# A change to a kernel

A Trainium2 kernel in Tile for eight cores. Each change is traced through the code before it is run; then its result is given, and at the end why.

## The inputs

From the reference program:

~~~python
kernel_name = 'mk_cond_resid_d2_seqx_r4_b4075b'
~~~

The reference program's inputs, by name, type and shape, before any split over the cores:

~~~text
x: bfloat16 [64, 64, 256]
cond_1024: bfloat16 [64, 256]
L0_cond_weight: bfloat16 [512, 512]
L0_cond_bias: bfloat16 [512]
L1_cond_gate_w: bfloat16 [768, 4]
L1_cond_gate_b: bfloat16 [4]
L1_cond_time_w: bfloat16 [256, 8]
L1_cond_time_b: bfloat16 [8]
L1_cond_ew1: bfloat16 [4, 256, 1024]
L1_cond_eb1: bfloat16 [4, 1024]
L1_cond_ew2: bfloat16 [4, 1024, 256]
L1_cond_eb2: bfloat16 [4, 256]
L1_cond_sw1: bfloat16 [256, 1024]
L1_cond_sb1: bfloat16 [1024]
L1_cond_sw2: bfloat16 [1024, 256]
L1_cond_sb2: bfloat16 [256]
~~~

## The kernel

This version passes the check below.

~~~python
import numpy as np
from contextlib import ExitStack
import concourse.bass as bass
from concourse import mybir
from concourse.libnrt import PhysicalAddress
from concourse.replica_groups import get_dma_mask_from_physical, logical_to_physical_core_id
BF = mybir.dt.bfloat16
F32 = mybir.dt.float32
ALU = mybir.AluOpType
ACT = mybir.ActivationFunctionType
ENG = mybir.EngineType
AX = mybir.AxisListType
TB = 8
T = 64
U = 256
E = 4
HEAD = 21
GROUPS = [(0, 6), (6, 13), (13, 21), (21, 28), (28, 35), (35, 42), (42, 50), (50, 57), (57, 64)]
COL = 0.513
WINDOW = 632.0
MM = 27.0
W1 = {4: 2, 0: 6, 1: 9, 3: 13, 2: 17}
W2 = {4: 4, 0: 8, 1: 11, 3: 15, 2: 19}
BLOCKS = [(0, 16), (16, 32), (32, 48), (48, 57), (57, 64)]
def live(g):
    t0, t1 = GROUPS[g]
    drop = (2,) if t1 <= HEAD else (1,) if t0 >= HEAD and t1 <= 2 * HEAD else ()
    return [e for e in (0, 1, 3, 2) if e not in drop]
def input_shard_spec():
    ax = ("core_a", "core_b", "hbm")
    return {"x": (ax, None, None), "cond_1024": (ax, None)}
def kernel(tc, ins, outs):
    nc = tc.nc
    out = outs[0]
    ng = len(GROUPS)
    with ExitStack() as es:
        cp = es.enter_context(tc.sbuf_pool(name="const", bufs=1))
        wk = es.enter_context(tc.sbuf_pool(name="work", bufs=2))
        x = ins["x"]
        xtok = cp.tile([128, 4, U], BF, name="xtok")
        w0 = cp.tile([128, 4, 512], BF, name="w0")
        w0d = ins["L0_cond_weight"][:, :].rearrange("(k p) n -> p k n", p=128)
        h0 = cp.tile([TB, U], BF, name="h0")
        brow = cp.tile([128, 512], BF, name="brow")
        rows = cp.tile([128, 128], BF, name="rows")
        def load_x(g, eng):
            eng.dma_start(out=xtok[:, g, :], in_=x[:, 16 * g:16 * g + 16, :].rearrange("b t u -> t b u"))
        nc.sync.dma_start(out=w0[:, 2:4, :], in_=w0d[:, 2:4, :])
        nc.scalar.dma_start(out=w0[:, 0:2, :], in_=w0d[:, 0:2, :])
        load_x(0, nc.sync)
        nc.scalar.dma_start(out=h0[:], in_=ins["cond_1024"][:, :])
        nc.vector.memset(brow[:], 0.0)
        nc.vector.memset(brow[0:1, 0:256], 1.0)
        nc.scalar.dma_start(out=brow[1:2, :], in_=ins["L0_cond_bias"][None, :])
        nc.scalar.preload_act_table_set("gelu_apprx_tanh_and_others")
        ident = cp.tile([128, 128], BF, name="ident")
        warm = cp.tile([128, 512], BF, name="warm")
        nc.gpsimd.memset(warm[:], 0.0)
        nc.gpsimd.memset(ident[:], 1.0)
        nc.gpsimd.affine_select(out=ident[:], in_=ident[:], compare_op=ALU.is_equal, fill=0.0, base=0,
                                pattern=[[-1, 128]], channel_multiplier=1)
        ones = cp.tile([128, 128], BF, name="ones")
        nc.gpsimd.memset(ones[:], 1.0)
        D0 = [[cp.tile([128, 8, 4], F32, name=f"d0_{q}{i}") for i in range(2)] for q in range(2)]
        for q in range(2):
            for i in range(2):
                nc.gpsimd.memset(D0[q][i][:, :, 0], 0.0)
                nc.gpsimd.memset(D0[q][i][:, :, 1], -1.0)
                nc.gpsimd.memset(D0[q][i][:, :, 3], 1.0)
        for g in range(1, 4):
            load_x(g, nc.sync)
        nc.vector.memset(rows[:], 0.0)
        w1 = [cp.tile([128, 2, 1024], BF, name=f"w1_{e}") for e in range(5)]
        w2 = [cp.tile([128, 8, U], BF, name=f"w2_{e}") for e in range(5)]
        for e in (4, 0, 1, 3, 2):
            a, b = (ins["L1_cond_sw1"][:, :], ins["L1_cond_sw2"][:, :]) if e == 4 else (ins["L1_cond_ew1"][e, :, :], ins["L1_cond_ew2"][e, :, :])
            nc.sync.dma_start(out=w1[e][:], in_=a.rearrange("(k p) n -> p k n", p=128))
            nc.sync.dma_start(out=w2[e][:], in_=b.rearrange("(k p) n -> p k n", p=128))
        rx = [cp.tile([64, u1 - u0, U], BF, name=f"rx{b}") for b, (u0, u1) in enumerate(BLOCKS)]
        nc.gpsimd.dma_start(out=rows[0:32, :], in_=ins["L1_cond_eb1"][:, :].rearrange("e (c p) -> (e c) p", p=128))
        nc.gpsimd.dma_start(out=rows[32:40, :], in_=ins["L1_cond_sb1"][:].rearrange("(c p) -> c p", p=128))
        nc.gpsimd.dma_start(out=rows[40:48, :], in_=ins["L1_cond_eb2"][:, :].rearrange("e (c p) -> (e c) p", p=128))
        nc.gpsimd.dma_start(out=rows[48:50, :], in_=ins["L1_cond_sb2"][:].rearrange("(c p) -> c p", p=128))
        gw = cp.tile([128, 6, E], BF, name="gw")
        nc.gpsimd.dma_start(out=gw[:], in_=ins["L1_cond_gate_w"][:, :].rearrange("(a p) e -> p a e", p=128))
        tw = cp.tile([128, 2, 8], BF, name="tw")
        nc.gpsimd.dma_start(out=tw[:], in_=ins["L1_cond_time_w"][:, :].rearrange("(k p) e -> p k e", p=128))
        gb = cp.tile([128, 12], BF, name="gb")[96:104]
        nc.gpsimd.dma_start(out=gb[:, 0:4], in_=ins["L1_cond_gate_b"][None, :].broadcast_to([TB, 4]))
        nc.gpsimd.dma_start(out=gb[:, 4:12], in_=ins["L1_cond_time_b"][None, :].broadcast_to([TB, 8]))
        GT = cp.tile([128, 4, 2, E], BF, name="GT")
        gs = cp.tile([128, 6, E], F32, name="gs")
        nc.gpsimd.tensor_scalar(out=gs[:, 0:2, :], in0=gw[:, 0:2, :], scalar1=1.0 / 64, scalar2=None, op0=ALU.mult)
        nc.gpsimd.tensor_scalar(out=gs[:, 2:6, :], in0=gw[:, 2:6, :], scalar1=1.0 / 43, scalar2=None, op0=ALU.mult)
        nc.gpsimd.tensor_tensor(out=GT[:, 0], in0=gs[:, 0:2, :], in1=gs[:, 2:4, :], op=ALU.add)
        nc.gpsimd.tensor_tensor(out=GT[:, 1], in0=gs[:, 0:2, :], in1=gs[:, 4:6, :], op=ALU.add)
        nc.gpsimd.tensor_tensor(out=gs[:, 0:2, :], in0=gs[:, 0:2, :], in1=gs[:, 2:4, :], op=ALU.add)
        nc.gpsimd.tensor_tensor(out=GT[:, 2], in0=gs[:, 0:2, :], in1=gs[:, 4:6, :], op=ALU.add)
        nc.gpsimd.tensor_scalar(out=GT[:, 3], in0=GT[:, 2], scalar1=0.5, scalar2=None, op0=ALU.mult)
        for b in range(len(BLOCKS)):
            nc.gpsimd.tensor_copy(rx[b][:, 0, 0:4], GT[0:64, 3, 0, :])
        xT = cp.tile([128, 2, T * TB], BF, name="xT")
        hT0 = cp.tile([128, 2, TB], BF, name="hT0")
        H0 = cp.tile([128, 2, TB], BF, name="H0")
        rowsT = cp.tile([128, 50], F32, name="rowsT")
        D1 = [cp.tile([128, 16, 4], F32, name=f"d1_{i}") for i in range(2)]
        hist = cp.tile([128, T, 16, 4], BF, name="hist")
        x1T = cp.tile([128, 2, T * TB], BF, name="x1T")
        base = cp.tile([128, 2, T * TB], BF, name="base")
        ysb = [cp.tile([128, 2, T * TB], BF, name=f"y{e}") for e in range(E)]
        prod = [cp.tile([128, 2, T * TB], BF, name=f"pr{e}") for e in range(E)]
        mine = [cp.tile([128, U], BF, name=f"mine{b}") for b in range(len(BLOCKS))]
        S = cp.tile([128, 96 + 5 * 16], BF, name="S")
        nc.gpsimd.memset(S[:], 0.0)
        nc.gpsimd.memset(prod[2][:, :, 0:HEAD * TB], 0.0)
        nc.gpsimd.memset(prod[1][:, :, HEAD * TB:2 * HEAD * TB], 0.0)
        pR = es.enter_context(tc.psum_pool(name="pR", bufs=1))
        R = [[pR.tile([128, T, TB], F32, name=f"R{j}{q}") for q in range(2)] for j in range(2)]
        banks = [pR.tile([128, 512], F32, name=f"bank{i}") for i in range(4)]
        idle = list(range(4))
        act_q, dve_q, pe_q, pre_q, l1_q, l2_q = [], [], [], [], [], []
        def take(shape):
            i = idle.pop(0)
            n = int(np.prod(shape))
            v = banks[i][:, 0:n]
            return i, v if len(shape) == 1 else v.rearrange("p (a b) -> p a b", a=shape[0])
        clock = [0]
        def xpose(g, cut):
            bk, p = take([2, 128])
            for k in range(2):
                nc.tensor.matmul(p[:, k, :], lhsT=xtok[:, g, k * 128:(k + 1) * 128], rhs=ident[:], start=True, stop=True)
            def copy(c0, c1):
                nc.vector.tensor_copy(xT[:, :, g * 128 + c0:g * 128 + c1], p[:, :, c0:c1])
                if c1 == 128:
                    idle.append(bk)
                    have[g] = clock[0]
            for c0, c1 in zip((0,) + cut, cut + (128,)):
                dve_q.append((200.0, lambda c0=c0, c1=c1: copy(c0, c1)))
        def pre(j, q, t0, t1, first):
            o = R[j][q][:, t0:t1, :]
            col = slice(j * 256 + q * 128, j * 256 + q * 128 + 128)
            res = []
            for i, (lhsT, rhs) in enumerate(((w0[:, 0, col], xT[:, 0, t0 * TB:t1 * TB]), (w0[:, 1, col], xT[:, 1, t0 * TB:t1 * TB]),
                                             (brow[:, col], ones[:, 0:(t1 - t0) * TB]))):
                res.append(((t1 - t0) * TB / 2.4 + 3, lambda: have.get(t0 // 16, 99) < clock[0],
                            lambda i=i, lhsT=lhsT, rhs=rhs: nc.tensor.matmul(o, lhsT=lhsT, rhs=rhs, start=first and i == 0, stop=False, skip_group_check=True)))
            return res
        have = {}
        always = lambda: True
        free = lambda: len(idle) > 0
        def keep_warm(n):
            for _ in range(n):
                nc.tensor.matmul(banks[idle[0]][:], lhsT=warm[:, 0:128], rhs=warm[:], start=True, stop=True)
        with tc.manual_schedule(engines={ENG.PE, ENG.DVE}):
            keep_warm(8)
            nc.vector.tensor_scalar(out=w0[:, 2:4, :], in0=w0[:, 2:4, :], scalar1=0.5, scalar2=None, op0=ALU.mult)
            xpose(0, (64,))
            hb0, p = take([2, TB])
            for k in range(2):
                nc.tensor.matmul(p[:, k, :], lhsT=h0[:, k * 128:(k + 1) * 128], rhs=ident[0:TB, 0:TB], start=True, stop=True)
            keep_warm(1)
            dve_q.pop(0)[1]()
            nc.vector.tensor_scalar(out=H0[:], in0=p, scalar1=2.0, scalar2=None, op0=ALU.mult)
            nc.vector.tensor_copy(D1[0][:, :, 1:3], p.rearrange("p k b -> p (k b)")[:, :, None].to_broadcast([128, 16, 2]))
            dve_q.append((80.0, lambda: (nc.vector.tensor_copy(hT0[:], p), idle.append(hb0))))
            hflat = hT0[:].rearrange("p k b -> p (k b)")
            for q in range(2):
                for j in range(2):
                    for _, _, go in pre(j, q, 0, 8, True):
                        go()
        def ffn(g):
            t0, t1 = GROUPS[g]
            s = slice(t0 * TB, t1 * TB)
            n = (t1 - t0) * TB
            cpb = 4
            mm = max(25.0, n * COL)
            blocks = [b for b, (u0, u1) in enumerate(BLOCKS) if u0 < t1 and t0 < u1]
            hs, p1, p2, done, last = {}, {}, {}, {}, {}
            by_dve = {}
            on_dve = lambda e, c: by_dve.get((e, c // cpb))
            def bias(e, c):
                def go():
                    if c % cpb == 0:
                        if tail:
                            by_dve[e, c // cpb] = not gate and len(l1_q) > 20 and clk["DVE"] < clk["PE"] + 300.0
                        else:
                            by_dve[e, c // cpb] = sum(i[0] for i in dve_q) < 190 and clock[0] < T - 2
                        p1[e] = take([cpb, n])
                    if c == 0:
                        hs[e] = wk.tile([128, 8, 104], BF, name="hs", bufs=10)
                        done[e] = []
                        last[e] = 0
                    if on_dve(e, c):
                        return 0.0
                    r0 = e * 8 + c
                    nc.tensor.matmul(p1[e][1][:, c % cpb:c % cpb + 2, :], lhsT=rows[:], rhs=ident[:, r0:r0 + 2, None].to_broadcast([128, 2, n]),
                                     start=(c % cpb == 0), stop=False, skip_group_check=True)
                return (2 * n * COL, lambda: c % cpb or (len(idle) > 1 and clock[0] >= W1[e]), go,
                        lambda: 0.0 if c % cpb else free_at.get(idle[0], 0.0) if len(idle) > 1 else None)
            def l1(e, c, k):
                def go():
                    nc.tensor.matmul(p1[e][1][:, c % cpb, :], lhsT=w1[e][:, k, c * 128:c * 128 + 128], rhs=x1T[:, k, s],
                                     start=(on_dve(e, c) and c % cpb == 0 and k == 0), stop=(k == 1), skip_group_check=True)
                    if c % cpb == cpb - 1 and k == 1:
                        bk, pt = p1[e]
                        o = hs[e][:, c + 1 - cpb:c + 1, 0:n]
                        def gelu(src, slot):
                            if slot == "l1":
                                idle.append(bk)
                                free_at[bk] = clk["ACT"] + 150.0
                            nc.scalar.activation(out=o, in_=src, func=ACT.Gelu_apprx_tanh)
                            done[e].append(clk["ACT"] + 174.0 if tail else 0.0)
                            last[e] = clock[0]
                        def add():
                            r0 = e * 8 + c + 1 - cpb
                            hb = wk.tile([128, cpb, 104], F32, name="hb", bufs=3)
                            idle.append(bk)
                            free_at[bk] = clk["DVE"] + 150.0
                            nc.vector.tensor_tensor(out=hb[:, :, 0:n], in0=pt, in1=rowsT[:, r0:r0 + cpb, None].to_broadcast([128, cpb, n]), op=ALU.add)
                            act_q.append((cpb * n / 1.2 + 52.0, lambda: gelu(hb[:, :, 0:n], "hb"), clock[0], 9999.0))
                        if on_dve(e, c):
                            dve_q.append((cpb * n / 0.96 + 65.0, add))
                        else:
                            act_q.append((cpb * n / 1.2 + 52.0, lambda: gelu(pt, "l1"), clock[0], off[0]))
                return (mm, always, go, lambda: 0.0)
            def l2(e, m, c):
                def ready():
                    return c > 0 or (clock[0] >= W2[e] and len(done.get(e, ())) == 8 // cpb and last[e] < clock[0] and (m == 1 or len(idle) > 0))
                def go():
                    if m == 0 and c == 0:
                        p2[e] = take([2, n])
                    bk, pt = p2[e]
                    nc.tensor.matmul(pt[:, m, :], lhsT=w2[e][:, c, m * 128:m * 128 + 128], rhs=hs[e][:, c, 0:n], start=(c == 0), stop=(c == 7))
                    if m == 1 and c == 7:
                        def evac():
                            idle.append(bk)
                            free_at[bk] = clk["DVE"] + 150.0
                            for b in blocks:
                                todo[b, e] -= 1
                                got[b, e] = clk["DVE"] + 128.0
                            if e == 4:
                                for k in range(2):
                                    nc.vector.scalar_tensor_tensor(out=base[:, k, s], in0=pt[:, k, :], scalar=rowsT[:, 48 + k:49 + k], in1=x1T[:, k, s],
                                                                   op0=ALU.add, op1=ALU.add)
                            else:
                                nc.vector.tensor_tensor(out=ysb[e][:, :, s], in0=pt, in1=rowsT[:, 40 + 2 * e:42 + 2 * e, None].to_broadcast([128, 2, n]), op=ALU.add)
                        dve_q.append(((2 * n if e == 4 else 2 * n) / 0.96 + (130.0 if e == 4 else 65.0), evac))
                def when():
                    if m == 0 and c == 0 and not idle or len(done.get(e, ())) <= c // cpb:
                        return None
                    return max(done[e][c // cpb], free_at.get(idle[0], 0.0) if m == 0 and c == 0 else 0.0)
                return (mm, ready, go, when)
            for e in [4] + live(g):
                for c0 in range(0, 8, cpb):
                    l1_q.extend(bias(e, c) for c in range(c0, c0 + cpb, 2))
                    l1_q.extend(l1(e, c, k) for c in range(c0, c0 + cpb) for k in range(2))
                l2_q.extend(l2(e, m, c) for m in range(2) for c in range(8))
        todo = {(b, e): sum(u0 < t1 and t0 < u1 and e in [4] + live(g) for g, (t0, t1) in enumerate(GROUPS))
                for b, (u0, u1) in enumerate(BLOCKS) for e in range(5)}
        off = [0.0]
        tail = []
        got = {}
        free_at = {}
        clk = {"PE": 250.0, "ACT": 250.0, "DVE": 500.0}
        def run_pe(budget):
            off[0] = 216.0
            while True:
                for src in (pe_q, l2_q, l1_q):
                    if src and budget >= 0.6 * src[0][0] and src[0][1]():
                        break
                else:
                    return budget
                cost, _, go = src.pop(0)[:3]
                if go() == 0.0:
                    continue
                off[0] += cost
                budget -= cost
        def run_act(until):
            at = 566.0
            while act_q:
                cost, go, step, ready = act_q[0]
                start = at if step < clock[0] else max(at, ready + 200.0)
                if start + cost > until:
                    break
                act_q.pop(0)
                go()
                at = start + cost
        def run_dve(at):
            while dve_q and at + dve_q[0][0] <= 1500.0:
                cost, go = dve_q.pop(0)
                go()
                at += cost
        def x1_of(g):
            s = slice(*GROUPS[g])
            for k in range(2):
                v = lambda a: a[:, k, GROUPS[g][0] * TB:GROUPS[g][1] * TB].rearrange("p (t b) -> p t b", b=TB)
                nc.vector.scalar_tensor_tensor(out=v(x1T), in0=hist[:, s, k * TB:(k + 1) * TB, 3], scalar=0.5, in1=v(xT), op0=ALU.mult, op1=ALU.add)
        def region_sum(i, a, t0, t1):
            with nc.allow_low_precision(reason="fp32 sums, rounded once as matmul operands"):
                nc.vector.reduce_sum(S[:, 96 + 16 * i:112 + 16 * i].rearrange("p (k b) -> p k b", b=TB), a[:, :, t0 * TB:t1 * TB].rearrange("p k (t b) -> p k b t", b=TB), axis=AX.X)
        def last_sum():
            with nc.allow_low_precision(reason="fp32 sums, rounded once as matmul operands"):
                nc.vector.reduce_sum(S[:, 160:176], hist[:, 57:62, :, 3].rearrange("p t j -> p j t"), axis=AX.X)
        smod = cp.tile([128, 8], F32, name="smod")[96:104]
        silu = cp.tile([128, 112], BF, name="silu")
        nc.gpsimd.memset(silu[:, 0:96], 0.0)
        wd = cp.tile([128, E, TB], BF, name="wd")
        nc.gpsimd.memset(wd[:], 0.0)
        th = cp.tile([128, 16], F32, name="th")
        def mod_act():
            nc.scalar.activation(out=th[:], in_=hflat, func=ACT.Tanh, scale=0.5)
        def mod_dve():
            nc.vector.tensor_scalar(out=th[:], in0=th[:], scalar1=0.5, scalar2=0.5, op0=ALU.mult, op1=ALU.add)
            nc.vector.tensor_tensor(out=silu[:, 96:112], in0=th[:], in1=hflat, op=ALU.mult)
        pm = []
        def mod_pe():
            bk, pt = take([8])
            pm.append(pt[96:104, :])
            for k in range(2):
                nc.tensor.matmul(pt[0:104, :], lhsT=silu[:, k * TB:k * TB + 104], rhs=tw[:, k, :], start=(k == 0), stop=(k == 1))
            def fin():
                idle.append(bk)
                nc.vector.tensor_tensor(out=smod[:], in0=pm[0], in1=gb[:, 4:12], op=ALU.add)
            g2 = cp.tile([128, 4], F32, name="g2")[96:104]
            dve_q.append((80.0, fin))
            dve_q.append((80.0, lambda: nc.vector.tensor_scalar(out=smod[:, 0:4], in0=smod[:, 0:4], scalar1=1.0, scalar2=None, op0=ALU.add)))
            dve_q.append((80.0, lambda: nc.vector.tensor_tensor(out=g2[:], in0=smod[:, 0:4], in1=gb[:, 0:4], op=ALU.mult)))
            dve_q.append((80.0, lambda: nc.vector.tensor_tensor(out=smod[:, 4:8], in0=smod[:, 4:8], in1=g2[:], op=ALU.add)))
        def rows_pe():
            bk, pr = take([128])
            nc.tensor.matmul(pr, lhsT=rows[:], rhs=ident[:], start=True, stop=True)
            def fin():
                idle.append(bk)
                nc.vector.tensor_copy(rowsT[:], pr[:, 0:50])
            dve_q.append((110.0, fin))
        pz, pzb = [], []
        def gate_mm(r, k, lhsT, first=False, last=False):
            if not pz:
                pzb[:], pt = [idle[0]], take([E])[1]
                pz.append(pt[96:104, :])
                pz.append(pt[0:104, :])
            nc.tensor.matmul(pz[1], lhsT=lhsT, rhs=GT[:, r, k, :], start=first, stop=last, skip_group_check=True)
        def gate_early():
            res = []
            for i, r in enumerate((0, 1, 2, 2, 3)):
                for k in range(2):
                    first = i == 0 and k == 0
                    res.append((48.0, free if first else always, lambda r=r, k=k, i=i, first=first: gate_mm(r, k, S[:, 16 * i + k * TB:16 * i + k * TB + 104], first=first)))
            return res
        def gate_late(t):
            for k in range(2):
                gate_mm(3, k, hist[:, t - 6:t + 1, :, :].rearrange("p t j i -> p (t j) i")[:, k * TB:k * TB + 104, 3], last=(t == T - 1 and k == 1))
        gend = {t1: g for g, (t0, t1) in enumerate(GROUPS)}
        gend = {t1: g for g, (t0, t1) in enumerate(GROUPS)}
        with tc.manual_schedule(engines={ENG.PE, ENG.Activation, ENG.DVE}):
            for t in range(T):
                clock[0] = t
                par = t % 2
                for k in range(2):
                    rhs = H0[:, k, :] if t == 0 else hist[:, t - 1, k * TB:(k + 1) * TB, 3]
                    for q in range(2):
                        for j in range(2):
                            col = j * 256 + q * 128
                            nc.tensor.matmul(R[j][q][:, t, :], lhsT=w0[:, 2 + k, col:col + 128], rhs=rhs,
                                             start=False, stop=True, skip_group_check=True)
                for q in range(2):
                    nc.scalar.activation(out=D0[q][par][:, :, 2], in_=R[0][q][:, t, :], func=ACT.Tanh, scale=0.5)
                    nc.scalar.activation(out=D1[par][:, q * TB:(q + 1) * TB, 0:4:3].rearrange("p i j -> p j i"),
                                         in_=R[1][q][:, t, None, :].to_broadcast([128, 2, TB]), func=ACT.Tanh)
                for q in range(2):
                    nc.vector.tensor_tensor_scan(out=hist[:, t, q * TB:(q + 1) * TB, :].rearrange("p i j -> p (i j)"),
                                                 data0=D0[q][par][:].rearrange("p i j -> p (i j)"),
                                                 data1=D1[par][:, q * TB:(q + 1) * TB, :].rearrange("p i j -> p (i j)"),
                                                 initial=0.0, op0=ALU.mult, op1=ALU.add)
                if t == 0:
                    for g in range(4):
                        for q in range(2):
                            for j in range(2):
                                pre_q += pre(j, q, max(8, 16 * g), 16 * g + 16, False)
                if 1 <= t <= 3:
                    pe_q.append((110.0, free, lambda g=t: xpose(g, ())))
                if t == 1:
                    act_q.append((110.0, mod_act, 0, 0.0))
                if t == 2:
                    dve_q.append((150.0, mod_dve))
                if t == 19:
                    pe_q.insert(0, (2 * MM, free, mod_pe))
                if t == 3:
                    pe_q.append((56.0, free, rows_pe))
                for i, at, a, t0, t1 in ((0, 22, x1T, 0, 21), (1, 44, x1T, 21, 42), (3, 47, xT, 57, 64), (2, 57, x1T, 42, 57)):
                    if t == at:
                        dve_q.append((61.0 + 16 * (t1 - t0), lambda i=i, a=a, t0=t0, t1=t1: region_sum(i, a, t0, t1)))
                if t == 61:
                    dve_q.insert(0, (160.0, last_sum))
                if t == 62:
                    pe_q[0:0] = gate_early()
                if t == 63:
                    pe_q.insert(0, (200.0, always, lambda: gate_late(62)))
                npre = 0
                while npre < min(3, len(pre_q)) and pre_q[npre][1]():
                    npre += 1
                left = run_pe(WINDOW - 66.0 * npre)
                if left > 270 and t > 0 and idle:
                    keep_warm(2 if left > 530 else 1)
                for _ in range(npre):
                    pre_q.pop(0)[2]()
                a_load, d_load = sum(i[0] for i in act_q), sum(i[0] for i in dve_q) + (130.0 + 16 * (GROUPS[gend[t + 1]][1] - GROUPS[gend[t + 1]][0]) if t + 1 in gend else 0.0)
                by_act = t + 1 < T and d_load > 453.0 - 370.0 * (a_load <= 485.0) and d_load - 540.0 > a_load - 620.0
                run_act(1065.0 if by_act else 1195.0)
                at = 960.0
                if by_act:
                    nc.scalar.activation(out=D1[1 - par][:, :, 1:3], in_=hist[:, t, :, 3:4].to_broadcast([128, 16, 2]), func=ACT.Copy, scale=0.5)
                elif t + 1 < T:
                    nc.vector.tensor_scalar(out=D1[1 - par][:, :, 1:3], in0=hist[:, t, :, 3:4].to_broadcast([128, 16, 2]), scalar1=0.5, scalar2=None,
                                            op0=ALU.mult)
                    at = 1047.0
                if t + 1 in gend:
                    g = gend[t + 1]
                    x1_of(g)
                    at += 130.0 + 2 * TB * (GROUPS[g][1] - GROUPS[g][0])
                    ffn(g)
                if t + 1 < T:
                    run_dve(at)
        wv = cp.tile([128, E, TB], BF, name="wv")
        def gate_ops():
            V = nc.vector
            til = lambda n, sh: cp.tile([128] + sh[1:], F32, name=n)[96:104]
            z, d, q, den, pr, rank = (til(n, [TB, E]) for n in ("z", "d", "q", "den", "pr", "rank"))
            m, s2, gt, both = til("m", [TB, 1]), til("s2", [TB, 1]), til("gt", [TB, E, E]), til("both", [TB, 2 * E])
            res = []
            def op(name, deps, go, cost=73.0, eng="DVE"):
                res.append((name, deps, go, cost, eng))
            op("z", ["pz"], lambda: V.tensor_tensor(out=z[:], in0=pz[0], in1=smod[:, 0:4], op=ALU.mult))
            op("z2", ["z"], lambda: V.tensor_tensor(out=z[:], in0=z[:], in1=smod[:, 4:8], op=ALU.add))
            op("m", ["z2"], lambda: V.reduce_max(m[:], z[:], axis=AX.X))
            op("c0", ["z2"], lambda: V.tensor_tensor(out=gt[:, 0, :], in0=z[:], in1=z[:, 0:1].to_broadcast([TB, E]), op=ALU.is_gt))
            op("d", ["m"], lambda: V.tensor_scalar(out=d[:], in0=z[:], scalar1=m[:, 0:1], scalar2=None, op0=ALU.subtract), 131.0)
            op("q", ["d"], lambda: nc.scalar.activation(out=q[:], in_=d[:], func=ACT.Tanh, scale=0.5), 97.0, "ACT")
            for e in range(1, E):
                op("c", ["z2"], lambda e=e: V.tensor_tensor(out=gt[:, e, 0:e], in0=z[:, 0:e], in1=z[:, e:e + 1].to_broadcast([TB, e]), op=ALU.is_ge))
                op("c", ["z2"], lambda e=e: V.tensor_tensor(out=gt[:, e, e:E], in0=z[:, e:E], in1=z[:, e:e + 1].to_broadcast([TB, E - e]), op=ALU.is_gt))
            op("rank", ["c"], lambda: V.reduce_sum(rank[:], gt[:], axis=AX.X), 85.0)
            op("den", ["q"], lambda: V.tensor_scalar(out=den[:], in0=q[:], scalar1=-1.0, scalar2=1.0, op0=ALU.mult, op1=ALU.add))
            op("rec", ["den"], lambda: V.reciprocal(den[:], den[:]), 94.0)
            op("pr", ["rec"], lambda: V.scalar_tensor_tensor(out=pr[:], in0=q[:], scalar=1.0, in1=den[:], op0=ALU.add, op1=ALU.mult))
            op("both", ["pr", "rank"], lambda: V.scalar_tensor_tensor(out=both[:, 0:E], in0=rank[:], scalar=1.5, in1=pr[:], op0=ALU.is_lt, op1=ALU.mult))
            op("both2", ["pr"], lambda: V.tensor_scalar(out=both[:, E:2 * E], in0=pr[:], scalar1=1e-8, scalar2=None, op0=ALU.mult))
            op("s2", ["both", "both2"], lambda: V.reduce_sum(s2[:], both[:], axis=AX.X))
            op("rec2", ["s2"], lambda: V.reciprocal(s2[:], s2[:]))
            op("wd", ["rec2"], lambda: V.scalar_tensor_tensor(out=wd[96:104], in0=both[:, 0:E, None].to_broadcast([TB, E, TB]), scalar=s2[:, 0:1],
                                                              in1=ident[96:104, None, 96:104].to_broadcast([TB, E, TB]), op0=ALU.mult, op1=ALU.mult), 163.0)
            pw = banks[pzb[0]][:, 0:E * TB].rearrange("p (e b) -> p e b", e=E)
            op("pw", ["wd"], lambda: nc.tensor.matmul(pw, lhsT=ones[:], rhs=wd[:], start=True, stop=True), 125.0, "PE")
            def spread():
                V.tensor_copy(wv[:], pw)
                idle.append(pzb[0])
                free_at[pzb[0]] = clk["DVE"] + 150.0
            op("wv", ["pw"], spread, 98.0)
            return res
        regions = {0: [(0, 512)], 1: [(0, 168), (336, 512)], 2: [(168, 512)], 3: [(0, 512)]}
        nb = len(BLOCKS)
        PAD = [max(0, 72 - (u1 - u0) * TB) for u0, u1 in BLOCKS]
        made = {}
        def product(b, e):
            for lo, hi in regions[e]:
                lo, hi = max(lo, BLOCKS[b][0] * TB), min(hi, BLOCKS[b][1] * TB)
                if lo < hi:
                    nt = (hi - lo) // TB
                    v = lambda a: a[:, :, lo:hi].rearrange("p k (t b) -> p k t b", b=TB)
                    nc.vector.tensor_tensor(out=v(prod[e]), in0=v(ysb[e]), in1=wv[:, e, None, None, :].to_broadcast([128, 2, nt, TB]), op=ALU.mult)
        def combine(b, i):
            c0, c1 = BLOCKS[b][0] * TB, BLOCKS[b][1] * TB
            if b not in po:
                po[b] = take([U])
            bk, pt = po[b]
            a = base if i == 4 else prod[i]
            c0 -= PAD[b]
            added[b].append(i)
            for k in range(2):
                nc.tensor.matmul(pt[0:c1 - c0, k * 128:(k + 1) * 128], lhsT=a[:, k, c0:c1], rhs=ident[:],
                                 start=(len(added[b]) == 1 and k == 0), stop=(len(added[b]) == 5), skip_group_check=True)
            if len(added[b]) == 5:
                def copy():
                    nc.scalar.copy(mine[b][0:c1 - c0, :], pt[0:c1 - c0, :])
                    idle.append(bk)
                    free_at[bk] = clk["ACT"] + 150.0
                act_q.insert(0, (264.0, copy))
        po, added = {}, {b: [] for b in range(nb)}
        with tc.manual_schedule(engines={ENG.PE, ENG.Activation, ENG.DVE}):
            gate_late(T - 1)
            gate = gate_ops()
            tail.append(True)
            ends = {"pz": 250.0 + 97.0 + 25.0 + 200.0}
            lat = {"PE": 200.0, "ACT": 150.0, "DVE": 128.0}
            queues = {"ACT": [(i, 0.0) for i in act_q], "DVE": [(i, 0.0) for i in dve_q]}
            act_q.clear()
            dve_q.clear()
            def run(eng, start, cost, go):
                clk[eng] = start + cost
                go()
                for name, q in (("ACT", act_q), ("DVE", dve_q)):
                    queues[name] += [(i, clk[eng] + lat[eng]) for i in q]
                    q.clear()
            while True:
                best = []
                for k, (name, deps, go, cost, eng) in enumerate(gate):
                    if any(g[4] == eng for g in gate[:k]):
                        continue
                    if all(x in ends for x in deps) and not any(x == g[0] for g in gate for x in deps):
                        best.append((max([clk[eng]] + [ends[x] for x in deps]), -1, eng, cost, go, ("gate", k)))
                hold = min([i[0] for i in best if i[2] == "DVE"], default=1e9)
                for eng in ("ACT", "DVE"):
                    if queues[eng]:
                        (item, at) = queues[eng][0]
                        start = max(clk[eng], at)
                        if eng == "ACT" or start + item[0] < hold + 60.0:
                            best.append((start, 0, eng, item[0], item[1], ("queue", eng)))
                if not gate:
                    for b in range(nb):
                        if (b, 4) not in made and todo[b, 4] == 0:
                            made[b, 4] = got.get((b, 4), 0.0) + 50.0
                    ready = [(b, e) for b in range(nb) for e in range(E) if todo[b, e] == 0 and (b, e) not in made]
                    if ready:
                        b, e = ready[0]
                        n = (BLOCKS[b][1] - BLOCKS[b][0]) * TB
                        best.append((max(clk["DVE"], got.get((b, e), 0.0), ends["wv"]), 1, "DVE", 70.0 + n * 1.04, lambda b=b, e=e: product(b, e), ("made", (b, e))))
                    nxt = min((b for b in range(nb) if len(added[b]) < 5), default=nb)
                    if nxt < nb and (added[nxt] or idle):
                        terms = [(made[nxt, e], e) for e in range(5) if (nxt, e) in made and e not in added[nxt]]
                        if terms:
                            at, e = min(terms)
                            best.append((max(clk["PE"], at + 50.0, 0.0 if added[nxt] else free_at.get(idle[0], 0.0)), 0, "PE", 132.0, lambda e=e: combine(nxt, e), None))
                for r, q in ((2, l2_q), (1, l1_q)):
                    if q and q[0][3]() is not None:
                        best.append((max(clk["PE"], q[0][3]()), r, "PE", q[0][0], q[0][2], ("pe", q)))
                if not best:
                    break
                start, _, eng, cost, go, kind = min(best, key=lambda i: i[:2])
                if kind and kind[0] == "pe":
                    kind[1].pop(0)
                if kind and kind[0] == "queue":
                    queues[eng].pop(0)
                if kind and kind[0] == "made":
                    made[kind[1]] = start + cost + 128.0
                old = clk[eng]
                run(eng, start, cost, lambda: (None if go() != 0.0 else clk.__setitem__(eng, old)))
                if kind and kind[0] == "gate":
                    ends[gate[kind[1]][0]] = clk[eng] + lat[eng]
                    del gate[kind[1]]
        with tc.collective(replica_groups=[list(range(8))], shared_outs=[r[:] for r in rx], sems=nb) as cc:
            for arm in tc.SwitchCoreId([ENG.Pool, ENG.SP], n=128):
                rank = arm.logical % 8
                root = PhysicalAddress.from_phys(logical_to_physical_core_id(arm.logical - rank))
                spread = lambda phys: [i for i in range(16) if get_dma_mask_from_physical(phys, root.phys) >> i & 1]
                if rank:
                    engines = spread(arm.pa.phys)
                    for b, (u0, u1) in enumerate(BLOCKS):
                        cc.remote_dma_fused([bass.RemoteDMATransfer(
                            pieces=[([bass.Src(mine[b][PAD[b] + 8 * t:PAD[b] + 8 * t + 8, :])],
                                     [bass.Dst(rx[b][8 * rank:8 * rank + 8, t, :], rid=arm.pa.rid, pnc=root.pnc, write_sem=cc.sems[b].sem)])
                                    for t in range(j, u1 - u0, len(engines))], dma_engine_mask=1 << i) for j, i in enumerate(engines) if j < u1 - u0])
                else:
                    cc.wait_entry_barrier(synchronizes=[r[:] for r in rx])
                    for b, (u0, u1) in enumerate(BLOCKS):
                        n = sum(min(u1 - u0, len(spread(logical_to_physical_core_id(arm.logical + r)))) for r in range(1, 8))
                        cc.wait_inc(cc.sems[b], n, acquire=[rx[b][:]])
                    with tc.manual_schedule(engines={ENG.SP}):
                        for b, (u0, u1) in enumerate(BLOCKS):
                            nc.sync.dma_start(out=out[0:8, u0:u1, :].rearrange("b t u -> t b u"), in_=mine[b][PAD[b]:PAD[b] + (u1 - u0) * TB, :])
                            nc.sync.dma_start(out=out[8:64, u0:u1, :], in_=rx[b][8:64, :, :])
~~~

## The check

Each version is built for the chip and then run in the instruction-level simulator with its race detector on. The run must end, and the outputs must be finite and agree with the reference within bounds. A version can fail by a data race, a semaphore race, a deadlock, NaN or inf, wrong values, a read of memory that it has not written, or a refusal by the build. The simulator fills memory that was never written with NaN and refuses most reads of bytes that still belong to an earlier tile. Tile gives a tile its slot at its first write; tiles of one tag take their slots in the order in which the code first writes them, while other ready work may be reordered; a deadlock over slots is found when the kernel is built.

## Change 1, to the kernel above

~~~diff
--- before.py
+++ after.py
@@ -18,6 +18,7 @@
 GROUPS = [(0, 6), (6, 13), (13, 21), (21, 28), (28, 35), (35, 42), (42, 50), (50, 57), (57, 64)]
 COL = 0.513
 WINDOW = 632.0
+STEP = 862.0
 MM = 27.0
 W1 = {4: 2, 0: 6, 1: 9, 3: 13, 2: 17}
 W2 = {4: 4, 0: 8, 1: 11, 3: 15, 2: 19}
@@ -184,7 +185,7 @@
                         if tail:
                             by_dve[e, c // cpb] = not gate and len(l1_q) > 20 and clk["DVE"] < clk["PE"] + 300.0
                         else:
-                            by_dve[e, c // cpb] = sum(i[0] for i in dve_q) < 190 and clock[0] < T - 2
+                            by_dve[e, c // cpb] = sum(i[0][0] for i in queues["DVE"]) < 190 and clock[0] < T - 2
                         p1[e] = take([cpb, n])
                     if c == 0:
                         hs[e] = wk.tile([128, 8, 104], BF, name="hs", bufs=10)
@@ -196,7 +197,7 @@
                     nc.tensor.matmul(p1[e][1][:, c % cpb:c % cpb + 2, :], lhsT=rows[:], rhs=ident[:, r0:r0 + 2, None].to_broadcast([128, 2, n]),
                                      start=(c % cpb == 0), stop=False, skip_group_check=True)
                 return (2 * n * COL, lambda: c % cpb or (len(idle) > 1 and clock[0] >= W1[e]), go,
-                        lambda: 0.0 if c % cpb else free_at.get(idle[0], 0.0) if len(idle) > 1 else None)
+                        lambda: 0.0 if c % cpb else max(x1_at[g], free_at.get(idle[0], 0.0)) if len(idle) > 1 and clock[0] >= W1[e] else None)
             def l1(e, c, k):
                 def go():
                     nc.tensor.matmul(p1[e][1][:, c % cpb, :], lhsT=w1[e][:, k, c * 128:c * 128 + 128], rhs=x1T[:, k, s],
@@ -209,7 +210,7 @@
                                 idle.append(bk)
                                 free_at[bk] = clk["ACT"] + 150.0
                             nc.scalar.activation(out=o, in_=src, func=ACT.Gelu_apprx_tanh)
-                            done[e].append(clk["ACT"] + 174.0 if tail else 0.0)
+                            done[e].append(clk["ACT"] + 174.0)
                             last[e] = clock[0]
                         def add():
                             r0 = e * 8 + c + 1 - cpb
@@ -217,11 +218,11 @@
                             idle.append(bk)
                             free_at[bk] = clk["DVE"] + 150.0
                             nc.vector.tensor_tensor(out=hb[:, :, 0:n], in0=pt, in1=rowsT[:, r0:r0 + cpb, None].to_broadcast([128, cpb, n]), op=ALU.add)
-                            act_q.append((cpb * n / 1.2 + 52.0, lambda: gelu(hb[:, :, 0:n], "hb"), clock[0], 9999.0))
+                            act_q.append((cpb * n / 1.2 + 52.0, lambda: gelu(hb[:, :, 0:n], "hb")))
                         if on_dve(e, c):
                             dve_q.append((cpb * n / 0.96 + 65.0, add))
                         else:
-                            act_q.append((cpb * n / 1.2 + 52.0, lambda: gelu(pt, "l1"), clock[0], off[0]))
+                            act_q.append((cpb * n / 1.2 + 52.0, lambda: gelu(pt, "l1")))
                 return (mm, always, go, lambda: 0.0)
             def l2(e, m, c):
                 def ready():
@@ -246,7 +247,7 @@
                                 nc.vector.tensor_tensor(out=ysb[e][:, :, s], in0=pt, in1=rowsT[:, 40 + 2 * e:42 + 2 * e, None].to_broadcast([128, 2, n]), op=ALU.add)
                         dve_q.append(((2 * n if e == 4 else 2 * n) / 0.96 + (130.0 if e == 4 else 65.0), evac))
                 def when():
-                    if m == 0 and c == 0 and not idle or len(done.get(e, ())) <= c // cpb:
+                    if clock[0] < W2[e] or m == 0 and c == 0 and not idle or len(done.get(e, ())) <= c // cpb:
                         return None
                     return max(done[e][c // cpb], free_at.get(idle[0], 0.0) if m == 0 and c == 0 else 0.0)
                 return (mm, ready, go, when)
@@ -258,38 +259,44 @@
         todo = {(b, e): sum(u0 < t1 and t0 < u1 and e in [4] + live(g) for g, (t0, t1) in enumerate(GROUPS))
                 for b, (u0, u1) in enumerate(BLOCKS) for e in range(5)}
         off = [0.0]
-        tail = []
-        got = {}
-        free_at = {}
-        clk = {"PE": 250.0, "ACT": 250.0, "DVE": 500.0}
-        def run_pe(budget):
-            off[0] = 216.0
+        tail, gate = [], []
+        got, free_at, x1_at = {}, {}, {}
+        clk = {"PE": 0.0, "ACT": 0.0, "DVE": 0.0}
+        lat = {"PE": 200.0, "ACT": 160.0, "DVE": 150.0}
+        queues = {"ACT": [], "DVE": []}
+        def flush(at):
+            for name, q in (("ACT", act_q), ("DVE", dve_q)):
+                queues[name] += [(i, at) for i in q]
+                q.clear()
+        def run(eng, start, cost, go):
+            flush(0.0)
+            old, clk[eng] = clk[eng], start + cost
+            if go() == 0.0:
+                clk[eng] = old
+            flush(clk[eng] + lat[eng])
+        def run_pe(begin, end):
+            clk["PE"] = begin
             while True:
-                for src in (pe_q, l2_q, l1_q):
-                    if src and budget >= 0.6 * src[0][0] and src[0][1]():
-                        break
-                else:
-                    return budget
+                found = []
+                for r, src in enumerate((pe_q, l2_q, l1_q)):
+                    if src:
+                        at = (0.0 if src[0][1]() else None) if src is pe_q else src[0][3]()
+                        if at is not None and max(at, clk["PE"]) + 0.6 * src[0][0] <= end:
+                            found.append((max(at, clk["PE"] + 20.0), r, src))
+                if not found:
+                    return end - clk["PE"]
+                at, _, src = min(found, key=lambda i: i[:2])
                 cost, _, go = src.pop(0)[:3]
-                if go() == 0.0:
-                    continue
-                off[0] += cost
-                budget -= cost
-        def run_act(until):
-            at = 566.0
-            while act_q:
-                cost, go, step, ready = act_q[0]
-                start = at if step < clock[0] else max(at, ready + 200.0)
-                if start + cost > until:
-                    break
-                act_q.pop(0)
-                go()
-                at = start + cost
-        def run_dve(at):
-            while dve_q and at + dve_q[0][0] <= 1500.0:
-                cost, go = dve_q.pop(0)
-                go()
-                at += cost
+                run("PE", max(clk["PE"], at - 20.0), cost, go)
+        def run_queue(eng, at, end):
+            clk[eng] = at
+            while True:
+                fit = [(max(clk[eng], rd), i) for i, (item, rd) in enumerate(queues[eng]) if max(clk[eng], rd) + item[0] <= end]
+                if not fit:
+                    return
+                start, i = min(fit)
+                item = queues[eng].pop(i)[0]
+                run(eng, start, item[0], item[1])
         def x1_of(g):
             s = slice(*GROUPS[g])
             for k in range(2):
@@ -323,9 +330,9 @@
                 nc.vector.tensor_tensor(out=smod[:], in0=pm[0], in1=gb[:, 4:12], op=ALU.add)
             g2 = cp.tile([128, 4], F32, name="g2")[96:104]
             dve_q.append((80.0, fin))
-            dve_q.append((80.0, lambda: nc.vector.tensor_scalar(out=smod[:, 0:4], in0=smod[:, 0:4], scalar1=1.0, scalar2=None, op0=ALU.add)))
-            dve_q.append((80.0, lambda: nc.vector.tensor_tensor(out=g2[:], in0=smod[:, 0:4], in1=gb[:, 0:4], op=ALU.mult)))
-            dve_q.append((80.0, lambda: nc.vector.tensor_tensor(out=smod[:, 4:8], in0=smod[:, 4:8], in1=g2[:], op=ALU.add)))
+            dve_q.append((200.0, lambda: nc.vector.tensor_scalar(out=smod[:, 0:4], in0=smod[:, 0:4], scalar1=1.0, scalar2=None, op0=ALU.add)))
+            dve_q.append((200.0, lambda: nc.vector.tensor_tensor(out=g2[:], in0=smod[:, 0:4], in1=gb[:, 0:4], op=ALU.mult)))
+            dve_q.append((200.0, lambda: nc.vector.tensor_tensor(out=smod[:, 4:8], in0=smod[:, 4:8], in1=g2[:], op=ALU.add)))
         def rows_pe():
             bk, pr = take([128])
             nc.tensor.matmul(pr, lhsT=rows[:], rhs=ident[:], start=True, stop=True)
@@ -380,7 +387,7 @@
                 if 1 <= t <= 3:
                     pe_q.append((110.0, free, lambda g=t: xpose(g, ())))
                 if t == 1:
-                    act_q.append((110.0, mod_act, 0, 0.0))
+                    act_q.append((110.0, mod_act))
                 if t == 2:
                     dve_q.append((150.0, mod_dve))
                 if t == 19:
@@ -391,7 +398,7 @@
                     if t == at:
                         dve_q.append((61.0 + 16 * (t1 - t0), lambda i=i, a=a, t0=t0, t1=t1: region_sum(i, a, t0, t1)))
                 if t == 61:
-                    dve_q.insert(0, (160.0, last_sum))
+                    queues["DVE"].insert(0, ((160.0, last_sum), 0.0))
                 if t == 62:
                     pe_q[0:0] = gate_early()
                 if t == 63:
@@ -399,14 +406,15 @@
                 npre = 0
                 while npre < min(3, len(pre_q)) and pre_q[npre][1]():
                     npre += 1
-                left = run_pe(WINDOW - 66.0 * npre)
+                left = run_pe(t * STEP + 216.0, t * STEP + 216.0 + WINDOW - 66.0 * npre)
                 if left > 270 and t > 0 and idle:
                     keep_warm(2 if left > 530 else 1)
                 for _ in range(npre):
                     pre_q.pop(0)[2]()
-                a_load, d_load = sum(i[0] for i in act_q), sum(i[0] for i in dve_q) + (130.0 + 16 * (GROUPS[gend[t + 1]][1] - GROUPS[gend[t + 1]][0]) if t + 1 in gend else 0.0)
+                flush(0.0)
+                a_load, d_load = sum(i[0][0] for i in queues["ACT"]), sum(i[0][0] for i in queues["DVE"]) + (130.0 + 16 * (GROUPS[gend[t + 1]][1] - GROUPS[gend[t + 1]][0]) if t + 1 in gend else 0.0)
                 by_act = t + 1 < T and d_load > 453.0 - 370.0 * (a_load <= 485.0) and d_load - 540.0 > a_load - 620.0
-                run_act(1065.0 if by_act else 1195.0)
+                run_queue("ACT", t * STEP + 566.0, t * STEP + (1065.0 if by_act else 1195.0))
                 at = 960.0
                 if by_act:
                     nc.scalar.activation(out=D1[1 - par][:, :, 1:3], in_=hist[:, t, :, 3:4].to_broadcast([128, 16, 2]), func=ACT.Copy, scale=0.5)
@@ -417,10 +425,11 @@
                 if t + 1 in gend:
                     g = gend[t + 1]
                     x1_of(g)
+                    x1_at[g] = t * STEP + at + 100.0 + 2 * TB * (GROUPS[g][1] - GROUPS[g][0]) + 150.0
                     at += 130.0 + 2 * TB * (GROUPS[g][1] - GROUPS[g][0])
                     ffn(g)
                 if t + 1 < T:
-                    run_dve(at)
+                    run_queue("DVE", t * STEP + at, t * STEP + 1500.0)
         wv = cp.tile([128, E, TB], BF, name="wv")
         def gate_ops():
             V = nc.vector
@@ -484,23 +493,15 @@
                     nc.scalar.copy(mine[b][0:c1 - c0, :], pt[0:c1 - c0, :])
                     idle.append(bk)
                     free_at[bk] = clk["ACT"] + 150.0
-                act_q.insert(0, (264.0, copy))
+                act_q.append((264.0, copy))
         po, added = {}, {b: [] for b in range(nb)}
         with tc.manual_schedule(engines={ENG.PE, ENG.Activation, ENG.DVE}):
             gate_late(T - 1)
-            gate = gate_ops()
+            gate += gate_ops()
             tail.append(True)
-            ends = {"pz": 250.0 + 97.0 + 25.0 + 200.0}
-            lat = {"PE": 200.0, "ACT": 150.0, "DVE": 128.0}
-            queues = {"ACT": [(i, 0.0) for i in act_q], "DVE": [(i, 0.0) for i in dve_q]}
-            act_q.clear()
-            dve_q.clear()
-            def run(eng, start, cost, go):
-                clk[eng] = start + cost
-                go()
-                for name, q in (("ACT", act_q), ("DVE", dve_q)):
-                    queues[name] += [(i, clk[eng] + lat[eng]) for i in q]
-                    q.clear()
+            zero = (T - 1) * STEP + 597.0
+            clk.update(PE=zero + 250.0, ACT=max(clk["ACT"], zero + 250.0), DVE=zero + 500.0)
+            ends = {"pz": zero + 572.0}
             while True:
                 best = []
                 for k, (name, deps, go, cost, eng) in enumerate(gate):
@@ -542,10 +543,9 @@
                     queues[eng].pop(0)
                 if kind and kind[0] == "made":
                     made[kind[1]] = start + cost + 128.0
-                old = clk[eng]
-                run(eng, start, cost, lambda: (None if go() != 0.0 else clk.__setitem__(eng, old)))
+                run(eng, start, cost, go)
                 if kind and kind[0] == "gate":
-                    ends[gate[kind[1]][0]] = clk[eng] + lat[eng]
+                    ends[gate[kind[1]][0]] = clk[eng] + (128.0 if eng == "DVE" else lat[eng])
                     del gate[kind[1]]
         with tc.collective(replica_groups=[list(range(8))], shared_outs=[r[:] for r in rx], sems=nb) as cc:
             for arm in tc.SwitchCoreId([ENG.Pool, ENG.SP], n=128):
~~~

### Trace

1. The hunks, in order.
   - `STEP = 862.0` is a new host-side constant.
   - `bias`: `by_dve` reads `queues["DVE"]`. Its fourth element gains `x1_at[g]` and the `W1` gate.
   - `gelu`: `done[e]` always receives `clk["ACT"] + 174.0`. ACT entries become pairs.
   - `when` in `l2` gains the `W2` gate.
   - `run_pe`, `run_act` and `run_dve` become clocked versions: `run_pe(begin, end)` and `run_queue`, with `flush`, `run` and `queues`.
   - `mod_pe`: three costs change from 80 to 200.
   - `last_sum` goes to the front of `queues["DVE"]`.
   - The step loop passes absolute times and sets `x1_at`.
   - The tail keeps `queues`, `gate` and `clk` from the loop.
   - No tile, shape, tag, semaphore or DMA changes. What changes is the emission order on PE, ACT and DVE, touching the four `banks`, `hs` (10 slots) and `hb` (3 slots).

2. Names. `queues`, `gate` and `x1_at` are defined before any closure that uses them runs, and `x1_at[g]` is set before `ffn(g)`. `gate += gate_ops()` would make `gate` local only inside a nested function; it stands in the kernel body, so that is fine.

3. Can `run_queue` reorder the `smod` chain? It takes `min(fit)` over (start, index). The four entries share one ready time and `fin` costs 80 against 200, so `fin` fits whenever the others do. The other three have equal costs and index order decides. This closes on the 200.0 costs.

4. Is `last_sum` early enough? It has index 0 and ready time 0.0 at t=61, after that step's scan was emitted. It costs 160 in a window of at least 453, and `gate_early` comes at t=62. Closed.

5. Are banks reused too soon? `idle.append(bk)` happens only when the reader itself is emitted, and a later writer follows it in the trace. Closed.

6. What guards `l2`? The old `run_pe` used `ready()`, which demanded `len(done.get(e, ())) == 8 // cpb` for c=0, so both halves had been emitted. The new one uses `src[0][3]()`, which is `when`: as far as `done` goes, it returns None only if `len(done.get(e, ())) <= c // cpb`. For c = 0..3 a single entry in `done[e]` suffices, and entries carry no half number. Can half 1's gelu be emitted while half 0's is not? Half 0 may go through DVE (`add`, then `gelu` from `hb`) while half 1 goes straight to ACT. This needs a run by hand.

7. Group 0 (n=48, matmul 24.6, add 265). While `pre_q` lasts (48 entries, three a step, t=1..16) PE runs from 216 to 650.
   - t=6: e4 half 0 goes to DVE. Its add (265) makes the queue exceed 190, so half 1 goes to ACT; five of its matmuls are emitted.
   - t=7: half 1 ends at 290. ACT emits half 0 at 566 and half 1 at 778. The order is right.
   - t=8: `l2` for e4 runs from 216 to 610.
   - e0, e1 and e3 follow the same pattern up to t=14. Each add is emitted in the step its last matmul is, so half 0 stays first.

8. Group 1 (n=56, matmul 28.7, bias 57.5, add 298.3) comes next.
   - t=14: after e3's last two matmuls (265), e4 half 0 goes to DVE and ends at 495. Half 1 takes its biases and one matmul. The add is emitted at 1047, so its gelu is ready at offset 633 of t=15.
   - t=15: `l2` for e3 takes 216 to 610, then one more e4 matmul. ACT emits e4 half 0 at 633 to 872.
   - t=16: `l2` for e4 emits c=0..3 (to 331), and c=4 waits. e4 half 1 ends at 503; its gelu is ready at 703 and done at 942. e0 half 0 chooses DVE because the DVE queue is empty, and five of its eight matmuls fit (to 647).

9. t=17: `npre` is 0, so PE ends at 848. e4's second `done` time is 942+174-862 = 254. One e0 matmul runs (to 245), then the remaining twelve `l2` matmuls of e4 (to 589). `evac` for e4 is queued: 116.7 + 130 = 246.7. Two more e0 matmuls end half 0 near 647, and its add (298.3) is queued behind. Half 1's bias sees 545 ≥ 190, so it is on ACT; three of its matmuls fit.
   - DVE: `by_act` holds (ACT load 0), so `at` is 960. `evac` ends at 1206.7; 1206.7 + 298.3 = 1505 exceeds 1500. The add does not fit and stays queued.

10. t=18: the five remaining matmuls of e0 half 1 end at 360, and its gelu is ready at 560. e1 then takes half 0 on ACT (queue 298 ≥ 190), leaving one idle bank. ACT runs before DVE in the step: e0 half 1's gelu is emitted at 566 to 805, so `done[0]` becomes one entry, 979. Only afterwards does DVE emit e0 half 0's add, whose gelu enters the ACT queue.

11. t=19: PE is emitted before ACT. `mod_pe` goes first. The head of `l2_q` is e0, m=0, c=0: clock 19 ≥ `W2[0]` = 8, a bank is idle (e0 half 1's and half 0's banks came back at t=18), and `len(done[0])` is 1 > 0. `when` returns 979-862 = offset 117, already past. So `rhs=hs[e][:, c, 0:n]` for c=0..3 is emitted.
   - Only `hs[e][:, 4:8]` has been written. The gelu for `hs[e][:, 0:4]` is emitted in this step's `run_queue("ACT", ...)`, after the matmuls in the trace, so Tile sees it as a write after the read and cannot order it first.
   - This is the sixth `hs` tile of ten slots, so the bytes were never written at all.

12. How firm is this? The margin in step 9 is 5 units, but both costs are exact and `at` cannot be below 960. Other chances exist: at a step with `t + 1 in gend` for a seven-step group, `at` is at least 1202, and 1202 + 298.3 also exceeds 1500, so any half 0 add for n=56 queued there slips a step too. The passing code let adds slip as well, but `ready()` waited for both entries.

13. `hb` slots: adds are chosen only when the DVE queue is below 190 and ACT drains about two gelus a step, so three slots look sufficient up to the failing step. No cycle was found there.

14. Weighing: the unguarded `l2` read is met first, at t=19 by the hand count. The unwritten half of `hs` is NaN fill; the root event is the read of memory never written. The forecast is such a read, with a NaN report as the nearest alternative. A pass would need the hand timing to be off here and at every later chance.

Verdict before the run: it reads memory that it has not written, or goes out of bounds (chance of passing: 14 in 100).

### Result

The version read memory that it had not written, or went out of bounds.

~~~text
concourse.bass_interp.WorkerFailure: Worker process crashed during simulation: 1 (exit code 1), 2 (exit code 1), 3 (exit code 1), 4 (exit code 1), 5 (exit code 1), 6 (exit code 1), 7 (exit code 1), 8 (exit code 1)
Worker 1 raised RuntimeError: Attempt to read data for sbuf tensor hs_657 (id: 72) accessed memory that's uninitialized
(The other workers' errors are in this exception's `raised`, and on stderr.)
~~~

## Trying a fix

Steps 6, 10 and 11 found it: the uninitialized read of `hs_657` is an `l2` matmul admitted by `when`, which counts entries of `done[e]` without knowing their half. Recording each time under its half makes `when` wait for the chunks it reads, without losing the early start.

~~~diff
--- before.py
+++ after.py
@@ -190,5 +190,5 @@
                     if c == 0:
                         hs[e] = wk.tile([128, 8, 104], BF, name="hs", bufs=10)
-                        done[e] = []
+                        done[e] = {}
                         last[e] = 0
                     if on_dve(e, c):
@@ -211,5 +211,5 @@
                                 free_at[bk] = clk["ACT"] + 150.0
                             nc.scalar.activation(out=o, in_=src, func=ACT.Gelu_apprx_tanh)
-                            done[e].append(clk["ACT"] + 174.0)
+                            done[e][c // cpb] = clk["ACT"] + 174.0
                             last[e] = clock[0]
                         def add():
@@ -248,5 +248,5 @@
                         dve_q.append(((2 * n if e == 4 else 2 * n) / 0.96 + (130.0 if e == 4 else 65.0), evac))
                 def when():
-                    if clock[0] < W2[e] or m == 0 and c == 0 and not idle or len(done.get(e, ())) <= c // cpb:
+                    if clock[0] < W2[e] or m == 0 and c == 0 and not idle or c // cpb not in done.get(e, ()):
                         return None
                     return max(done[e][c // cpb], free_at.get(idle[0], 0.0) if m == 0 and c == 0 else 0.0)
~~~

Every `l2` matmul on chunk c now follows the gelu that writes that half, in both the loop and the tail, and `done` is fresh for each group. `p2` may hold a bank while half 1 is pending; with `pz` or `po` held too, two of four banks remain, enough for `bias`. The remaining risk is a fault hidden behind this one, such as no idle bank for `gate_early` at t=62 or a late sum. It weighs moderately. Chance of passing: 77 in 100.

The patched version passed the check.

The run confirms that keying `done[e]` by half cures the fault; the patched version was not run on a chip. It gives up only the emissions made too soon, and the same `when` also covers the tail. The try credits "Steps 6, 10 and 11", but 10 and 11 place the read at t=19, where a hand count reaches it at t=15. The try's "two of four banks remain" leaves out half 1's own `p1` bank. While that is held too, one bank remains, and `bias`, which wants `len(idle) > 1`, waits for a release. The feared bank shortage did not fail the check.

## Why change 1 failed

The rule comes from the code and the message: a read must follow, in emission order, the write of the bytes it reads. Before the change, the step loop's `run_pe` asked `ready()`, which wanted both entries.

By hand count the halves first cross in group 0, at e=3. At t=14 half 0's last three matmuls end at 291 and its `add` (265) is queued on DVE. Half 1, sent to ACT because 265 ≥ 190, ends at 589.5, so its gelu is ready at 789.5. ACT is emitted before DVE, so that gelu (to 1001.5, within 1065) precedes half 0's `add`. At t=15 `l2` reads chunks 0 to 3 while only 4 to 7 are written.

A chip would be harmed (not run): Tile has no earlier write to wait for and the product uses stale bytes. In the passing kernel's tail the same count stands in `when`; no run shows a crossing there.

The trace in hindsight. Step 6 found the cause. Step 7 miscounts, steps 8 to 11 build on it, and they place the read too late.

Step 7 says "matmul 24.6", but `mm = max(25.0, n * COL)` gives 25.0 for n=48. So its "ends at 290" is 291 and "216 to 610" is 616. Its "same pattern" is false: at t=10 the DVE queue holds only e0's `evac` (165 < 190), so both halves of e1 go through DVE, and e1's last twelve `l2` matmuls fall at t=13. They end at 516; five matmuls of e3 half 0 follow, to 641, and three are left (at 24.6 a sixth would have fitted). "half 0 stays first" is false as well: an `add` emitted in the step of its last matmul still comes after that step's ACT, and there e3 crosses. Step 8's "e3's last two matmuls" and its DVE route for e4 half 0 fall with it: at t=14 the DVE queue holds 265, so that half goes to ACT.

The sum 1505 in step 9 is right, but the read comes at t=15, before that step is reached. Step 13's "about two gelus a step" was not counted. The patched version settles step 13's slot doubt for the build and steps 3 to 5 as far as the simulator goes. No second fault showed.

To carry over. When a change lets work run on a partial result in a host-side scheduler, check that the readiness record names the part that was written, not how many parts are finished, wherever the parts can be emitted in another order than the reader assumes, as when they take different engine routes.
